# A change to a kernel

A Trainium2 kernel in raw Bass. Each change is traced through the code before it is run; then its result is given, and at the end why.

## The inputs

From the reference program:

~~~python
kernel_name = 'mk_adaln_d1_jaxref_r8_c0fe92'
~~~

The reference program's inputs, by name, type and shape:

~~~text
L0_attn_hidden_states: float32 [1, 2048, 512]
L0_attn_W_in: float32 [2048, 512]
L0_attn_conv_w: float32 [1024, 4]
L0_attn_conv_b: float32 [1024]
L0_attn_Wx: float32 [64, 1024]
L0_attn_dt_ln_w: float32 [32]
L0_attn_b_ln_w: float32 [16]
L0_attn_c_ln_w: float32 [16]
L0_attn_Wdt: float32 [1024, 32]
L0_attn_dt_bias: float32 [1024]
L0_attn_A: float32 [1024, 16]
L0_attn_D_param: float32 [1024]
L0_attn_W_out: float32 [512, 1024]
L0_ffn_W: float32 [512, 512]
L0_ffn_b: float32 [512]
L0_ffn_A: float32 [512, 32]
L0_ffn_Bmat: float32 [32, 512]
L0_ffn_LiMEs: float32 [8, 32]
L0_c: float32 [1, 512]
L0_wmod: float32 [512, 3072]
~~~

## The kernel

This version passes the check below. Parts that the changes do not touch are left out, as marked.

~~~python
import concourse.bass as bass
from concourse import mybir
from contextlib import ExitStack
L, H, D, NS, R, K = 2048, 512, 1024, 16, 32, 4
E, RANK = 8, 32
P = 128
T = 256
NC = L // T
TT = T // P
DB = D // P
KT = H // P
HB = DB // 2
PAIRS = DB // 2
ITEMS = 2 * NS
BANKS = 2 * ITEMS
RING = 4
SAVE_LAG = 3
EARLY = 8
LATE = 7
ADD_LAG = 2
USES = 8
GROUP = 2
SLOT_LOADS = NS // GROUP // 2
XP = R + 2 * NS
class Chunk:
    def __init__(self, k, turn, par):
        self.k, self.turn, self.par = k, turn, par
        self.links = {}
    def first(self):
        return isinstance(self.k, int) and self.k == 0
    def later(self, n):
        return not isinstance(self.k, int) or self.k >= n
def static(k):
    return Chunk(k, k // 2, k % 2)
def build(nc, x, w_in, conv_w, conv_b, w_x, dt_w, b_w, c_w, w_dt, dt_bias, a_neg, d_par, w_out,
          ffn_w, ffn_b, ffn_a, bmat, limes, limes_t, cond, wmod, out):
    f32 = mybir.dt.float32
    ALU = mybir.AluOpType
    ACT = mybir.ActivationFunctionType
    AX = mybir.AxisListType.X
    with ExitStack() as ctx:
        def sb(name, *shape):
            return ctx.enter_context(nc.sbuf_tensor(name, list(shape), f32))
        def bank(name):
            return ctx.enter_context(nc.psum_tensor(name, [P, 512], f32))
        def sem(name):
            return ctx.enter_context(nc.semaphore(name))
# ... lines 48 to 77 left out
        ub = sb("ub", P, DB, T)
# ... lines 79 to 92 left out
        delta = [sb(f"delta{i}", P, DB, T) for i in range(2)]
        du = [sb(f"du{i}", P, DB, T) for i in range(2)]
# ... lines 95 to 100 left out
        ge = [sb(f"ge{i}", P, 2, T) for i in range(2)]
# ... lines 102 to 120 left out
        b_dram = nc.dram_tensor("b_rows", [2, NS, T], f32, kind="Internal").ap()
        base_dram = nc.dram_tensor("base", [L, H], f32, kind="Internal").ap()
        z_dram = nc.dram_tensor("z", [NC * RANK, T], f32, kind="Internal").ap()
        stt = [bank(f"stt{i}") for i in range(2 * TT)]
        fp = [bank(f"fp{i}") for i in range(2)]
        bp = [bank(f"bp{i}") for i in range(2)]
        def nothing(c, p):
            pass
        def two(b):
            return (b if isinstance(b, bass.AP) else b[:, :]).rearrange("p (a t) -> p a t", a=2)
        w_loaded = [sem(f"w_loaded{i}") for i in range(4)]
        cond_loaded = sem("cond_loaded")
        mod_loaded = [sem(f"mod_loaded{i}") for i in range(2)]
        fa_pe = sem("fa_pe")
        fa_act = sem("fa_act")
        const_made = sem("const_made")
        cond_e = sem("cond_e")
        cond_u = sem("cond_u")
        cond_bc = sem("cond_bc")
        mod_full = sem("mod_full")
        mod_abs = sem("mod_abs")
        mod_made = sem("mod_made")
# ... lines 143 to 147 left out
        f_used = [sem(f"f_used{i}") for i in range(2)]
# ... lines 149 to 158 left out
        f_ln = sem("f_ln")
        f_du = sem("f_du")
# ... lines 161 to 164 left out
        f_glink = sem("f_glink")
        b_out = sem("b_out")
        brow_in = [sem(f"brow_in{i}") for i in range(2)]
        decay_ready = sem("decay_ready")
        scan_done = sem("scan_done")
        drive_ready = sem("drive_ready")
        carry_saved = sem("carry_saved")
        st_turned = sem("st_turned")
        y_added = sem("y_added")
        r_full = [sem(f"r_full{i}") for i in range(2)]
        r_used = [sem(f"r_used{i}") for i in range(2)]
        g_y = sem("g_y")
        g_cut = sem("g_cut")
        g_s = sem("g_s")
        g_alink = sem("g_alink")
        xr_in = sem("xr_in")
        r_var = sem("r_var")
        r_rstd = sem("r_rstd")
        r_xn = sem("r_xn")
        r_vlink = sem("r_vlink")
        r_alink = sem("r_alink")
# ... lines 186 to 194 left out
        GATE_USES = PAIRS // 2
        Y, ATTN, NORM, LIN, ADAPT = 0, 2, 3, 4, 5
        def before(c, use):
            last = isinstance(c.k, int) and c.k == NC - 1
            gates_between = 0 if last or use < NORM else 1 if use == NORM else 2
            return USES * c.k + GATE_USES + use + gates_between
        def before_gates(c, use):
            return use if c.first() else USES * c.k - 3 + 2 * use
        LEAST = -41.0
        N_VLINKS, N_ALINKS = 3, 1
        F_VLINKS, F_ALINKS, F_GLINKS = 18, 13, 4
        R_VLINKS, R_ALINKS, G_ALINKS = 5, 1, 2 * PAIRS
        class Links:
            def __init__(self, eng, s, per):
                self.eng, self.s, self.per = eng, s, per
            def __call__(self, c, ins, wait=True, n=None):
                if n is None:
                    n = c.links[self.s.name] = c.links.get(self.s.name, 0) + 1
                ins.then_inc(self.s, 1)
                if wait:
                    self.eng.wait_ge(self.s, self.per * c.k + n)
            def close(self, c):
                assert c.links[self.s.name] == self.per, (self.s.name, c.links[self.s.name])
        out_ready = sem("out_ready")
        spots = [delta[0], du[0], delta[1], du[1], acc[1], y]
        base_tiles = [b[:].rearrange("p a b -> p (a b)").rearrange("p (t h) -> p t h", t=4)
                      for b in (delta[0], delta[1], du[0], du[1])]
        w_all = [16 * 10, 16, 16, 16 * 7]
        TAIL_W, TAIL_WT = 19, 5
        wt_all = [ub[0:E, 2 * q:2 * q + 2, :].rearrange("p a b -> p (a b)") for q in range(4)]
        block = ctx.enter_context(nc.Block())
        def over_chunks(eng, front, scan, back, gates, setup=lambda p: None, scanned=lambda: None):
            def chunk(prev2, prev, c, nxt, nxt2):
                for p in range(ITEMS):
                    scan(c, p)
                    late(prev2, prev, p)
                    if prev is not None:
                        back(prev, p)
                    if nxt is not None:
                        front(nxt, p)
                    if nxt2 is not None and p >= ITEMS - EARLY:
                        front(nxt2, p - ITEMS)
                    gates(c, p)
            def late(prev2, prev, p):
                if prev2 is not None and p < LATE:
                    back(prev2, ITEMS + p)
                if prev is not None and p < LATE:
                    gates(prev, ITEMS + p)
            c0 = static(0)
            for p in range(-EARLY, ITEMS):
                front(c0, p)
                setup(p)
                if p >= ITEMS - EARLY:
                    front(static(1), p - ITEMS)
            def at(k):
                return static(k) if 0 <= k < NC else None
            def fixed(k):
                chunk(at(k - 2), at(k - 1), at(k), at(k + 1), at(k + 2))
            fixed(0)
            fixed(1)
            with eng.Fori(0, NC // 2 - 2) as m:
                for j in range(2):
                    chunk(*(Chunk(2 * m + i, m + i // 2, i % 2) for i in range(j, j + 5)))
            fixed(NC - 2)
            fixed(NC - 1)
            scanned()
            last = static(NC - 1)
            for p in range(ITEMS):
                late(static(NC - 2), last, p)
                back(last, p)
            for p in range(LATE):
                back(last, ITEMS + p)
        @block.sync
        def _(sp):
            def load(dst, src, s):
                sp.dma_start(dst, src).then_inc(s, 16)
            def value(e):
                return e if isinstance(e, int) else sp.snap(e)
            load(cnd[:], cond, cond_loaded)
            mods = wmod.rearrange("(k p) (j n) -> j p k n", p=P, j=6)
            for j in (0, 1):
                load(spots[j][:].rearrange("p a b -> p (a b)").rearrange("p (k n) -> p k n", k=KT),
                     mods[j], mod_loaded[0])
            for i in range(2):
                load(xt[i][:], x[0, i * T:(i + 1) * T, :].rearrange("(t p) h -> p t h", p=P), x_in[i])
            load(bw[:], b_w[None, :].broadcast_to([P, NS]), w_loaded[0])
            load(cwt[:], c_w[None, :].broadcast_to([P, NS]), w_loaded[0])
            for dst, src in ((dtw, dt_w), (an, a_neg), (cw, conv_w), (cb, conv_b), (dtb, dt_bias),
                             (dp, d_par), (wx, w_x), (wdt, w_dt)):
                load(dst[:], src, w_loaded[0])
            load(win[:, :, 0:D], w_in[:, :, 0:D], w_loaded[1])
            for j in (2, 3, 4, 5):
                load(spots[j][:].rearrange("p a b -> p (a b)").rearrange("p (k n) -> p k n", k=KT),
                     mods[j], mod_loaded[1])
            load(win[:, :, D:2 * D], w_in[:, :, D:2 * D], w_loaded[2])
            for dst, src in ((wout, w_out), (fw, ffn_w), (fa, ffn_a), (fb, ffn_b), (bm, bmat),
                             (lim, limes), (limt, limes_t)):
                load(dst[:], src, w_loaded[3])
            def front(c, p):
                if p == -8 and c.later(2):
                    if c.later(3):
                        at, done = value(c.k * T), value(before(Chunk(c.k - 3, 0, 0), NORM) + 1)
                        sp.wait_ge(r_full[1], done)
                    else:
                        at = c.k * T
                        sp.wait_ge(f_full[1], 1)
                    load(xt[c.par][:], x[0, bass.ds(at, T), :].rearrange("(t p) h -> p t h", p=P),
                         x_in[c.par])
                if p == 24:
                    sp.wait_ge(f_used[1], USES * c.k + 6)
                    load(b_dram[c.par], b_t[:], b_out)
            def scan(c, p):
                if p == 0:
                    rows(c, 0)
                    rows(c, 1)
                elif p % (2 * GROUP) == 0 and p + 2 * GROUP < ITEMS:
                    rows(c, p // (2 * GROUP) + 1)
            def rows(c, g):
                if g == 0:
                    sp.wait_ge(b_out, 16 * c.k + 16)
                if g >= 2 or c.later(1):
                    sp.wait_ge(drive_ready, ITEMS * c.k + 2 * GROUP * (g - 1))
                load(brow[g % 2][:], b_dram[c.par, GROUP * g:GROUP * (g + 1), :][None].broadcast_to([P, GROUP, T]),
                     brow_in[g % 2])
# ... lines 319 to 336 left out
            sp.wait_ge(z_free, 16 * NC + 16)
            sp.wait_ge(r_full[0], USES * NC)
            load(zall.rearrange("r (c t) -> r c t", c=NC), z_dram.rearrange("(c r) t -> r c t", c=NC), z_in)
            sp.wait_ge(base_out, 32 * NC)
# ... lines 341 to 345 left out
                load(out[0, q * 512:(q + 1) * 512, :].rearrange("(t p) h -> p t h", p=P), b, out_done)
            sp.wait_ge(out_done, 16 * len(base_tiles))
        @block.tensor
        def _(pe):
            def mm(o, a, b, start=True, stop=True):
                return nc.tensor.matmul(o, a, b, start=start, stop=stop)
            wm = [s[:].rearrange("p a b -> p (a b)").rearrange("p (k n) -> p k n", k=KT) for s in spots]
            def mod_columns(pieces):
                for g, j in enumerate(pieces):
                    for m in range(KT):
                        for q in range(KT):
                            last = mm(bp[0][:, g * KT + m:g * KT + m + 1], wm[j][:, q, m * P:(m + 1) * P],
                                      cnt[:, 1, q:q + 1], q == 0, q == KT - 1)
                last.then_inc(mod_full, 1)
            def mod_rows(j):
                for q in range(KT):
                    last = mm(bp[1][:, :], cbc[:, q, :], wm[j][:, q, :], q == 0, q == KT - 1)
                last.then_inc(mod_full, 1)
            pe.wait_ge(cond_u, 1)
            pe.wait_ge(mod_loaded[0], 16 * 2)
            mod_columns((0, 1))
            pe.wait_ge(const_made, 3)
            def setup(p):
                if p == 10:
                    pe.wait_ge(mod_loaded[1], 16 * 4)
                    mod_columns((3, 4))
                    pe.wait_ge(cond_bc, 1)
                    mod_rows(2)
                if p == 19:
                    pe.wait_ge(mod_made, 5)
                    mod_rows(5)
                if p == 23:
                    pe.wait_ge(w_loaded[3], w_all[3])
                    for q in range(KT):
                        last = nc.tensor.transpose(bp[0][0:RANK, q * P:(q + 1) * P], fa[:, q, :], ident[:])
                    last.then_inc(fa_pe, 1)
                if p == 27:
                    pe.wait_ge(fa_act, 1)
                    for q in range(KT):
                        last = mm(bp[0][:, q * E:(q + 1) * E], fa_t[:, q * P:(q + 1) * P], limt[:])
                    last.then_inc(fa_pe, 1)
            def free(c, b, u):
                if u or c.later(1):
                    pe.wait_ge(f_used[b], USES * c.k + u)
            def rfree(b, uses):
                if not isinstance(uses, int) or uses:
                    pe.wait_ge(r_used[b], uses)
            def start_sum(c, h, tt, u):
                free(c, tt, u)
                for j in range(HB):
                    last = mm(fp[tt][:, j * P:(j + 1) * P], ub[:, HB * h + j, tt * P:(tt + 1) * P],
                              diag_d[:, HB * h + j, :])
                last.then_inc(f_full[tt], 1)
            def front(c, p):
                if p == -2:
                    pe.wait_ge(f_xn, c.k + 1)
                    for b in range(2):
                        free(c, b, 0)
                        for j in range(2):
                            for tt in range(TT):
                                last = nc.tensor.transpose(
                                    two(fp[b])[:, j, tt * P:(tt + 1) * P],
                                    xt[c.par][:, tt, (2 * b + j) * P:(2 * b + j + 1) * P], ident[:])
                        last.then_inc(f_full[b], 1)
                if 2 <= p < 2 + DB:
                    i, j = divmod(p - 2, 2)
                    if p == 2:
                        pe.wait_ge(f_used[0], USES * c.k + 1)
                        pe.wait_ge(f_used[1], USES * c.k + 1)
                        if c.first():
                            pe.wait_ge(w_loaded[1], 16)
                    if j == 0:
                        free(c, i % 2, 1 + i // 2)
                    for q in range(KT):
                        last = mm(two(fp[i % 2])[:, j, :], win[:, q, (2 * i + j) * P:(2 * i + j + 1) * P],
                                  ht_in[c.par][:, q, :], q == 0, q == KT - 1)
                    if j:
                        last.then_inc(f_full[i % 2], 1)
                if p == 12:
                    pe.wait_ge(f_u, PAIRS * c.k + 2)
                    if c.first():
                        pe.wait_ge(folded, 1)
                    start_sum(c, 0, 0, 3)
                    start_sum(c, 0, 1, 3)
                if p == 15:
                    pe.wait_ge(f_u, PAIRS * c.k + PAIRS)
                    free(c, 0, 4)
                    for tt in range(TT):
                        for i in range(DB):
                            last = mm(fp[0][:, tt * XP:(tt + 1) * XP], ub[:, i, tt * P:(tt + 1) * P], wx[:, i, :],
                                      i == 0, i == DB - 1)
                    last.then_inc(f_full[0], 1)
                if p == 17:
                    start_sum(c, 1, 1, 4)
                if p == 18:
                    start_sum(c, 1, 0, 5)
                if p == 21:
                    pe.wait_ge(f_bc, c.k + 1)
                    free(c, 1, 5)
                    for tt in range(TT):
                        nc.tensor.transpose(fp[1][0:R, tt * P:(tt + 1) * P], dtn[:, tt, :], ident[:])
                        last = nc.tensor.transpose(fp[1][0:NS, T + tt * P:T + (tt + 1) * P], bn[:, tt, :], ident[:])
                    last.then_inc(f_full[1], 1)
                if p in (22, 23, 25, 27):
                    i = (22, 23, 25, 27).index(p)
                    b = i % 2
                    if i == 0:
                        pe.wait_ge(f_used[1], USES * c.k + 6)
                    free(c, b, 6 + i // 2)
                    for j in range(2):
                        last = mm(two(fp[b])[:, j, :], wdt[:, (2 * i + j) * P:(2 * i + j + 1) * P], dt_t[:])
                    last.then_inc(f_full[b], 1)
            def scan(c, p):
                item, h = ITEMS * c.k + p, p % 2
                pe.wait_ge(scan_done, item + 1)
                for tt in range(TT):
                    if p >= 2 or c.later(1):
                        pe.wait_ge(y_added, 2 * item + tt - 3)
                    for j in range(HB):
                        last = nc.tensor.transpose(stt[TT * h + tt][:, j * P:(j + 1) * P],
                                                   st[p % RING][:, j, 1 + tt * P:1 + (tt + 1) * P], ident[:])
                    last.then_inc(st_turned, 1)
            def back(c, p):
# ... lines 469 to 520 left out
                if p == 35:
# ... lines 522 to 524 left out
                    last.then_inc(r_full[1], 1)
            def gates(c, p):
                if c.first() and p == 18:
                    pe.wait_ge(fa_act, 2)
                    pe.wait_ge(mod_made, 6)
                if p in (18, 19, 20, 21, 25, 26, 28, 29):
                    i, j = divmod((18, 19, 20, 21, 25, 26, 28, 29).index(p), 2)
                    if c.first() and p == 18:
                        pe.wait_ge(w_loaded[2], 16)
                    if j == 0:
                        rfree(i % 2, before_gates(c, i // 2))
                    for q in range(KT):
                        last = mm(two(bp[i % 2])[:, j, :], win[:, q, D + (2 * i + j) * P:D + (2 * i + j + 1) * P],
                                  ht_in[c.par][:, q, :], q == 0, q == KT - 1)
                    if j:
                        last.then_inc(r_full[i % 2], 1)
            over_chunks(pe, front, scan, back, gates, setup)
            pe.wait_ge(t_link, TAIL_W)
            pe.wait_ge(f_used[0], USES * NC)
            pe.wait_ge(f_used[1], USES * NC)
            banks = [fp[0], fp[1], stt[2], stt[3]]
            for q in range(4):
# ... lines 547 to 562 left out
        def _(act):
            A = nc.scalar.activation
            nc.scalar.preload_act_table_set("natural_log_exp_and_others")
            act.wait_ge(cond_loaded, 16)
            A(cnt[:, 0, :], cnd[:], ACT.Exp, scale=-1.0).then_inc(cond_e, 1)
            def setup(p):
                if p == 0:
                    act.wait_ge(mod_made, 2)
                    act.wait_ge(w_loaded[0], w_all[0])
                if p in (15, 20):
                    g = (p - 15) // 5
                    act.wait_ge(mod_full, 3 + g)
                    A(gbc[:, g, :], bp[1][:, :], ACT.Abs).then_inc(mod_abs, 1)
                if p == 25:
                    act.wait_ge(fa_pe, 1)
                    act.wait_ge(mod_made, 6)
                    A(fa_t, bp[0][0:RANK, :], ACT.Copy).then_inc(fa_act, 1)
                if p == 30:
                    act.wait_ge(fa_pe, 2)
                    A(fw16[:, :, E:2 * E], bp[0][:, 0:KT * E].rearrange("p (a b) -> p a b", a=KT),
                      ACT.Copy).then_inc(fa_act, 1)
# ... lines 584 to 587 left out
            def front(c, p):
                k = c.k
                if p == -3:
                    act.wait_ge(f_var, k + 1)
                    nlink(c, A(frs[:, :, 0], fmv[:, :, 1], ACT.Ln), n=1)
                    A(frs[:, :, 0], frs[:, :, 0], ACT.Exp, scale=-0.5).then_inc(f_rstd, 1)
                if p in (1, 2):
                    b = p - 1
                    if c.later(2) and b == 0:
                        act.wait_ge(r_full[1], before_gates(static(k - 2) if isinstance(k, int) else
                                                            Chunk(k - 2, 0, 0), 1) + 1)
                    act.wait_ge(f_full[b], USES * k + 1)
                    for j in range(2):
                        q = 2 * b + j
                        last = A(ht_in[c.par][:, q, :], two(fp[b])[:, j, :], ACT.Identity,
                                 scale=mcol[:, 1, q:q + 1], bias=mcol[:, 0, q:q + 1])
                    last.then_inc(f_used[b], 1)
                if p in (5, 7, 9, 11):
                    i = (p - 5) // 2
                    act.wait_ge(f_full[i % 2], USES * k + 2 + i // 2)
                    if c.later(1):
                        act.wait_ge(f_conv, PAIRS * (k - 1) + i + 1)
                        act.wait_ge(f_du, PAIRS * (k - 1) + i + 1)
                        act.wait_ge(f_full[0], USES * (k - 1) + 6)
                    else:
                        act.wait_ge(const_made, 3)
                    A(upre[:, 2 * i:2 * i + 2, K - 1:], two(fp[i % 2]), ACT.Copy)
                    for j in range(2):
                        m = 2 * i + j
                        last = A(ub[:, m, :], two(fp[i % 2])[:, j, :], ACT.Identity, scale=cw[:, m, K - 1:K],
                                 bias=cb[:, m:m + 1])
                    last.then_inc(f_used[i % 2], 1)
                if p in (8, 10, 12, 14):
                    i = (p - 8) // 2
                    act.wait_ge(f_conv, PAIRS * k + i + 1)
                    flink(c, A(se[i % 2][:], se[i % 2][:], ACT.Exp, scale=-1.0))
                    flink(c, A(se[i % 2][:], se[i % 2][:], ACT.Ln, bias=1.0))
                    A(se[i % 2][:], se[i % 2][:], ACT.Exp, scale=-1.0).then_inc(f_s, 1)
                for at, h, tt, use in ((15, 0, 0, 3), (15, 0, 1, 3), (20, 1, 1, 4), (21, 1, 0, 5)):
                    if p == at:
                        act.wait_ge(f_full[tt], USES * k + use + 1)
                        A(acc[c.par][:, tt, h * 512:(h + 1) * 512], fp[tt][:, :], ACT.Copy).then_inc(f_used[tt], 1)
                if p == 19:
                    act.wait_ge(f_ms, k + 1)
                    flink(c, A(mr[:], ms[:], ACT.Ln))
                    A(mr[:], mr[:], ACT.Exp, scale=-0.5).then_inc(f_mrstd, 1)
                if p == 23:
                    act.wait_ge(f_full[1], USES * k + 6)
                    if c.later(1):
                        act.wait_ge(f_full[1], USES * k)
                        act.wait_ge(b_out, 16 * k)
                    A(dt_t[:], fp[1][0:R, 0:T], ACT.Copy)
                    A(b_t[:], fp[1][0:NS, T:2 * T], ACT.Copy).then_inc(f_used[1], 1)
                if p in (24, 26, 28, 29):
                    i = (24, 26, 28, 29).index(p)
                    b = i % 2
                    dl, e = delta[c.par], du[c.par]
                    act.wait_ge(f_full[b], USES * k + 7 + i // 2)
                    if c.later(2):
                        act.wait_ge(decay_ready, ITEMS * (k - 1))
                        act.wait_ge(drive_ready, ITEMS * (k - 1))
                    for j in range(2):
                        m = 2 * i + j
                        A(e[:, m, :], two(fp[b])[:, j, :], ACT.Abs, bias=dtb[:, m:m + 1])
                        last = A(dl[:, m, :], two(fp[b])[:, j, :], ACT.Relu, bias=dtb[:, m:m + 1])
                    last.then_inc(f_used[b], 1)
                    act.wait_ge(f_used[b], USES * k + 7 + i // 2)
                    s = slice(2 * i, 2 * i + 2)
                    flink(c, A(e[:, s, :], e[:, s, :], ACT.Exp, scale=-1.0))
                    A(e[:, s, :], e[:, s, :], ACT.Ln, bias=1.0).then_inc(f_ln, 1)
                if p == ITEMS - 1:
                    flink.close(c)
            def scan(c, p):
                n, h = divmod(p, 2)
                if c.first() and n == 0:
                    act.wait_ge(const_made, 3)
                if n == 0:
                    act.wait_ge(f_du, PAIRS * c.k + 2 * h + 2)
                if p >= 2 or c.later(1):
                    act.wait_ge(scan_done, ITEMS * c.k + p - 1)
                for j in range(HB):
                    m = HB * h + j
                    last = A(decay[h][:, j, 1:], delta[c.par][:, m, :], ACT.Exp, scale=an[:, n, m:m + 1])
                last.then_inc(decay_ready, 1)
            def back(c, p):
                k = c.k
                if p == 21:
                    act.wait_ge(r_var, k + 1)
                    rlink(c, A(brs[:, :, 0], bmv[:, :, 1], ACT.Ln))
                    A(brs[:, :, 0], brs[:, :, 0], ACT.Exp, scale=-0.5).then_inc(r_rstd, 1)
                if p in (25, 27):
                    b = (p - 25) // 2
# ... lines 680 to 693 left out
                if p == ITEMS - 1:
                    rlink.close(c)
            def gates(c, p):
                k = c.k
                if p in (21, 23, 28, 31):
                    i = (21, 23, 28, 31).index(p)
                    s = slice(2 * i, 2 * i + 2)
                    act.wait_ge(r_full[i % 2], before_gates(c, i // 2) + 1)
                    A(y[:, s, :], two(bp[i % 2]), ACT.Copy).then_inc(r_used[i % 2], 1)
                if p in (23, 30, 32, 34):
                    i = (23, 30, 32, 34).index(p)
                    act.wait_ge(g_cut, PAIRS * k + i + 1)
                    glink(c, A(ge[i % 2][:], ge[i % 2][:], ACT.Exp, scale=-1.0), n=2 * i + 1)
                    glink(c, A(ge[i % 2][:], ge[i % 2][:], ACT.Ln, bias=1.0), n=2 * i + 2)
                    A(ge[i % 2][:], ge[i % 2][:], ACT.Exp, scale=-1.0).then_inc(g_s, 1)
            over_chunks(act, front, scan, back, gates, setup)
            act.wait_ge(r_used[0], USES * NC)
            act.wait_ge(r_used[1], USES * NC)
            A(tw[0][:], hs[:], ACT.Abs, scale=odd[:]).then_inc(t_act, 1)
            A(tw[1][:], ds[:], ACT.Abs, scale=odd[:]).then_inc(t_act, 1)
            act.wait_ge(t_link, 8)
            A(tw[2][:], tw[2][:], ACT.Exp).then_inc(t_act, 1)
            act.wait_ge(t_link, 13)
            A(tw[3][:], tw[3][:], ACT.Exp, scale=-2.0).then_inc(t_act, 1)
            act.wait_ge(t_act, 4)
            A(tw[3][:], tw[3][:], ACT.Identity, bias=1.0).then_inc(t_act, 1)
            banks = [fp[0], fp[1], stt[2], stt[3]]
            for q in range(4):
# ... lines 722 to 724 left out
        def _(gp):
            G = nc.gpsimd
            G.memset(ident[:], 0.0).then_inc(setup_link, 1)
            G.memset(ones[:], 1.0).then_inc(const_made, 1)
            gp.wait_ge(setup_link, 1)
            G.affine_select(out=ident[:], in_=ident[:], compare_op=ALU.not_equal, fill=1.0, base=0,
                            pattern=[[-1, P]], channel_multiplier=1).then_inc(const_made, 1)
# ... lines 732 to 736 left out
            G.memset(carry[:], 0.0).then_inc(const_made, 1)
            gp.wait_ge(const_made, 3)
            gp.wait_ge(w_loaded[0], w_all[0])
            for i in range(DB):
                G.tensor_scalar(diag_d[:, i, :], ident[:], dp[:, i:i + 1], 1.0, ALU.mult, ALU.mult)
            G.tensor_scalar(wdt[:], wdt[:], dtw[:], 1.0, ALU.mult, ALU.mult).then_inc(folded, 1)
            glink = Links(gp, f_glink, F_GLINKS)
            def fold(p):
                if p == 15:
                    gp.wait_ge(w_loaded[3], w_all[3])
                    G.tensor_copy(fw16[:, :, 0:E], fw[:, :, 0:E])
                    G.tensor_copy(fb16[:, 0:E], fb[:, 0:E]).then_inc(folded, 1)
                if 16 <= p < 20:
                    if p == 16:
                        gp.wait_ge(mod_made, 6)
                    s = slice(2 * (p - 16), 2 * (p - 16) + 2)
                    G.tensor_tensor(wout[:, s, :], wout[:, s, :], gbc[:, 0:1, :].broadcast_to([P, 2, H]), ALU.mult)
                if 20 <= p < 22:
                    if p == 20:
                        gp.wait_ge(folded, 2)
                    s = slice(2 * (p - 20), 2 * (p - 20) + 2)
                    G.tensor_tensor(fw[:, s, :], fw[:, s, :], gbc[:, 1:2, :].broadcast_to([P, 2, H]), ALU.mult)
                if p == 22:
                    G.tensor_tensor(fb[:], fb[:], gbc[0:1, 1, :], ALU.mult)
                    G.tensor_tensor(bm[:], bm[:], gbc[0:RANK, 1, :], ALU.mult).then_inc(folded, 1)
            def front(c, p):
                if p in (9, 11, 13, 15):
                    i = (p - 9) // 2
                    s = slice(2 * i, 2 * i + 2)
                    gp.wait_ge(f_s, PAIRS * c.k + i + 1)
                    G.tensor_tensor(ub[:, s, :], ub[:, s, :], se[i % 2][:], ALU.mult).then_inc(f_u, 1)
                if p in (26, 28, 30, 31):
                    i = (26, 28, 30, 31).index(p)
                    s = slice(2 * i, 2 * i + 2)
                    gp.wait_ge(f_ln, PAIRS * c.k + i + 1)
                    glink(c, G.tensor_tensor(delta[c.par][:, s, :], delta[c.par][:, s, :], du[c.par][:, s, :], ALU.add))
                    G.tensor_tensor(du[c.par][:, s, :], delta[c.par][:, s, :], ub[:, s, :],
                                    ALU.mult).then_inc(f_du, 1)
                if p == ITEMS - 1:
                    glink.close(c)
            def scan(c, p):
                n, h = divmod(p, 2)
                item = ITEMS * c.k + p
                if n % GROUP == 0 and h == 0:
                    g = n // GROUP
                    gp.wait_ge(brow_in[g % 2], 16 * SLOT_LOADS * c.k + 16 * (g // 2) + 16)
                if n == 0:
                    gp.wait_ge(f_du, PAIRS * c.k + 2 * h + 2)
                w = st[p % RING]
                if p >= RING or c.later(1):
                    gp.wait_ge(st_turned, 2 * item - 6)
                    gp.wait_ge(carry_saved, item - 3)
                if p >= SAVE_LAG or c.later(1):
                    gp.wait_ge(scan_done, item - SAVE_LAG + 1)
                G.tensor_tensor(w[:, :, 1:], du[c.par][:, HB * h:HB * (h + 1), :],
                                brow[(n // GROUP) % 2][:, n % GROUP:n % GROUP + 1, :].broadcast_to([P, HB, T]),
                                ALU.mult)
                G.tensor_copy(w[:, :, 0], carry[:, n, HB * h:HB * (h + 1)]).then_inc(drive_ready, 1)
                if p >= SAVE_LAG or c.later(1):
                    m, g = divmod((p - SAVE_LAG) % ITEMS, 2)
                    G.tensor_copy(carry[:, m, HB * g:HB * (g + 1)],
                                  st[(p - SAVE_LAG) % RING][:, :, T]).then_inc(carry_saved, 1)
                if c.first():
                    fold(p)
            over_chunks(gp, front, scan, nothing, nothing)
            gp.wait_ge(t_link, 2)
            G.partition_all_reduce(tmr[:], tmx[:], P, bass.bass_isa.ReduceOp.max).then_inc(t_red, 1)
        @block.vector
        def _(dve):
            V = nc.vector
            steps = [0]
            def link0(ins):
                steps[0] += 1
                ins.then_inc(setup_v, 1)
                dve.wait_ge(setup_v, steps[0])
# ... lines 812 to 821 left out
            def columns(g):
                mv = bp[0][:, 0:2 * KT].rearrange("p (g m) -> p g m", g=2)
                V.tensor_copy(mcol[:, g:g + 2, :], mv).then_inc(mod_made, 1)
                dve.wait_ge(mod_made, 1 if g == 0 else 3)
                V.tensor_scalar(mcol[:, g + 1, :], mcol[:, g + 1, :], 1.0, None, ALU.add).then_inc(mod_made, 1)
            def setup(p):
                if p == -2:
                    dve.wait_ge(mod_full, 1)
                    columns(0)
                if p == 14:
                    dve.wait_ge(mod_full, 2)
                    columns(2)
                if p in (16, 21):
                    g = (p - 16) // 5
                    dve.wait_ge(mod_abs, g + 1)
                    sign = ge[1]
                    V.tensor_scalar(gbc[:, g, :], gbc[:, g, :], 0.25, None, ALU.max)
                    link0(V.tensor_scalar(sign[:], two(bp[1]), 0.0, 2.0, ALU.is_ge, ALU.mult))
                    V.scalar_tensor_tensor(two(gbc[:, g, :]), sign[:], -1.0, two(gbc[:, g, :]), ALU.add,
                                           ALU.mult).then_inc(mod_made, 1)
            nlink = Links(dve, n_vlink, N_VLINKS)
            flink = Links(dve, f_vlink, F_VLINKS)
            rlink = Links(dve, r_vlink, R_VLINKS)
            def front(c, p):
                k = c.k
                if p == -5:
                    dve.wait_ge(x_in[c.par], 16 * c.turn + 16)
                    V.bn_stats(fst[:, 0, :], xt[c.par][:, 0, :])
                    nlink(c, V.bn_stats(fst[:, 1, :], xt[c.par][:, 1, :]), n=1)
                    V.memset(unused[:], 0.0)
                    V.bn_aggr(fmv[:, 0, :], fst[:, 0, :])
                    nlink(c, V.bn_aggr(fmv[:, 1, :], fst[:, 1, :]), n=2)
                    V.tensor_scalar(fmv[:, :, 1], fmv[:, :, 1], 1e-5, None, ALU.add).then_inc(f_var, 1)
                if p == -3:
                    dve.wait_ge(f_rstd, k + 1)
# ... lines 857 to 862 left out
                if 5 <= p < 5 + DB:
                    i, j = divmod(p - 5, 2)
                    m = 2 * i + j
                    if j == 0:
                        dve.wait_ge(f_used[i % 2], USES * k + 2 + i // 2)
                        if c.first() and i == 0:
                            dve.wait_ge(w_loaded[0], w_all[0])
                        if i >= 2 or c.later(1):
                            dve.wait_ge(f_u, PAIRS * k + i - 1)
                    for q in range(K - 1):
                        ins = V.scalar_tensor_tensor(ub[:, m, :], upre[:, m, q:q + T], cw[:, m, q:q + 1], ub[:, m, :],
# ... lines 874 to 882 left out
                if p == 17:
                    dve.wait_ge(f_full[0], USES * k + 5)
                    V.tensor_copy(ssm[:], fp[0][:, 0:TT * XP].rearrange("p (a b) -> p a b", a=TT)).then_inc(f_used[0], 1)
                    dve.wait_ge(f_used[0], USES * k + 5)
                    flink(c, V.tensor_tensor(ssq[:], ssm[:], ssm[:], ALU.mult))
                    V.reduce_sum(ms[:, :, 0], ssq[:, :, 0:R], AX)
                    flink(c, V.reduce_sum(ms[:, :, 1:3], ssq[:, :, R:].rearrange("p a (g b) -> p a g b", g=2), AX))
                    V.tensor_scalar(ms[:, :, 0], ms[:, :, 0], 1.0 / R, 1e-6, ALU.mult, ALU.add)
                    V.tensor_scalar(ms[:, :, 1:3], ms[:, :, 1:3], 1.0 / NS, 1e-6, ALU.mult, ALU.add).then_inc(f_ms, 1)
                if p == 20:
                    dve.wait_ge(f_mrstd, k + 1)
                    if c.later(1):
                        dve.wait_ge(f_full[1], USES * (k - 1) + 6)
                    if c.later(2):
                        dve.wait_ge(y_added, BANKS * (k - 1))
                    for tt in range(TT):
                        V.tensor_scalar(dtn[:, tt, :], ssm[:, tt, 0:R], mr[:, tt, 0:1], None, ALU.mult)
                        V.scalar_tensor_tensor(bn[:, tt, :], ssm[:, tt, R:R + NS], mr[:, tt, 1:2], bw[:],
                                               ALU.mult, ALU.mult)
                        last = V.scalar_tensor_tensor(cn[c.par][:, tt, :], ssm[:, tt, R + NS:], mr[:, tt, 2:3],
                                                      cwt[:], ALU.mult, ALU.mult)
                    last.then_inc(f_bc, 1)
                    flink.close(c)
            def add_states(k, par, n, h):
                item = ITEMS * k + 2 * n + h
                for tt in range(TT):
                    dve.wait_ge(st_turned, 2 * item + tt + 1)
                    if n:
                        dve.wait_ge(y_added, 2 * item + tt - 3)
                    else:
                        dve.wait_ge(f_used[tt], USES * k + 4 + (0 if h == 0 else 2 - tt))
                        dve.wait_ge(f_bc, k + 1)
                    o = acc[par][:, tt, h * 512:(h + 1) * 512]
                    V.scalar_tensor_tensor(o, stt[TT * h + tt][:, :], cn[par][:, tt, n:n + 1], o, ALU.mult,
                                           ALU.add).then_inc(y_added, 1)
            def scan(c, p):
                n, h = divmod(p, 2)
                item = ITEMS * c.k + p
                dve.wait_ge(drive_ready, item + 1)
                dve.wait_ge(decay_ready, item + 1)
                w = st[p % RING][:].rearrange("p a t -> p (a t)")
                V.tensor_tensor_scan(w, decay[h][:].rearrange("p a t -> p (a t)"), w, 0.0, ALU.mult,
                                     ALU.add).then_inc(scan_done, 1)
                if p >= ADD_LAG:
                    add_states(c.k, c.par, *divmod(p - ADD_LAG, 2))
                elif c.later(1):
                    add_states(c.k - 1, 1 - c.par, *divmod(p - ADD_LAG + ITEMS, 2))
            def back(c, p):
                k = c.k
                if 7 <= p < 7 + PAIRS:
                    i = p - 7
                    dve.wait_ge(r_full[i % 2], before(c, Y + i // 2) + 1)
                    dve.wait_ge(g_y, PAIRS * k + i + 1)
                    s = slice(2 * i, 2 * i + 2)
                    V.tensor_tensor(y[:, s, :], two(bp[i % 2]), y[:, s, :], ALU.mult).then_inc(r_used[i % 2], 1)
                if p in (15, 19):
                    tt = (p - 15) // 4
                    if tt == 0:
                        dve.wait_ge(xr_in, 16 * k + 16)
                    dve.wait_ge(r_full[tt], before(c, ATTN) + 1)
                    V.tensor_tensor(xr[:, tt, :], bp[tt][:, :], xr[:, tt, :], ALU.add).then_inc(r_used[tt], 1)
                    dve.wait_ge(r_used[tt], before(c, ATTN) + 1)
                    rlink(c, V.bn_stats(bst[:, tt, :], xr[:, tt, :]), tt == 1)
                    if tt:
                        V.memset(unused[:], 0.0)
                        for t2 in range(TT):
                            rlink(c, V.bn_aggr(bmv[:, t2, :], bst[:, t2, :]), t2 == TT - 1)
                        V.tensor_scalar(bmv[:, :, 1], bmv[:, :, 1], 1e-5, None, ALU.add).then_inc(r_var, 1)
                if p == 21:
                    dve.wait_ge(r_rstd, k + 1)
# ... lines 953 to 955 left out
                                               brs[:, tt, 1:2], ALU.mult, ALU.add)
                    last.then_inc(r_xn, 1)
                if p in (32, 34):
                    tt = (p - 32) // 2
                    dve.wait_ge(r_full[tt], before(c, LIN) + 1)
                    V.tensor_tensor(xr[:, tt, :], bp[tt][:, :], xr[:, tt, :], ALU.add).then_inc(r_used[tt], 1)
                if p == ITEMS - 1:
                    rlink.close(c)
            def gates(c, p):
                if c.first() and p == 21:
                    dve.wait_ge(fa_pe, 2)
                if p in (21, 23, 29, 32):
                    i = (21, 23, 29, 32).index(p)
                    s = slice(2 * i, 2 * i + 2)
                    dve.wait_ge(r_used[i % 2], before_gates(c, i // 2) + 1)
                    if i >= 2 or c.later(1):
                        dve.wait_ge(g_y, PAIRS * c.k + i - 1)
                    V.tensor_scalar(ge[i % 2][:], y[:, s, :], LEAST, None, ALU.max).then_inc(g_cut, 1)
                if p in (24, 31, 33, 35):
                    i = (24, 31, 33, 35).index(p)
                    s = slice(2 * i, 2 * i + 2)
                    dve.wait_ge(g_s, PAIRS * c.k + i + 1)
                    V.tensor_tensor(y[:, s, :], y[:, s, :], ge[i % 2][:], ALU.mult).then_inc(g_y, 1)
            def scanned():
                for p in range(ITEMS - ADD_LAG, ITEMS):
                    add_states(NC - 1, 1, *divmod(p, 2))
            over_chunks(dve, front, scan, back, gates, setup, scanned)
            t = [0]
            def tl(ins):
                t[0] += 1
                ins.then_inc(t_link, 1)
                dve.wait_ge(t_link, t[0])
            def each(v):
                return v[:, :, None].broadcast_to([P, lt, E])
# ... lines 990 to 1024 left out
            for i in range(lt):
                dve.wait_ge(t_pe, 8 + i + 1)
                o = base_tiles[i // 4][:, i % 4, :]
                V.tensor_tensor(o, banks[i % 4][:, :], o, ALU.add).then_inc(out_ready, 1)
INS = ["x", "w_in", "conv_w", "conv_b", "w_x", "dt_w", "b_w", "c_w", "w_dt", "dt_bias", "a_neg", "d_par", "w_out",
       "ffn_w", "ffn_b", "ffn_a", "bmat", "limes", "limes_t", "cond", "wmod"]
def kernel(**inputs):
# ... lines 1032 to 1035 left out
    def tiles(a):
        return a.reshape(a.shape[0] // P, P, -1).transpose(1, 0, 2)
    def column(a):
        return a.reshape(-1, P).T
    at = "L0_attn_"
# ... lines 1041 to 1065 left out
    for name in INS:
        a = np.ascontiguousarray(data[name])
        arrays[name] = a
        args.append(nc.dram_tensor(name, a.shape, mybir.dt.from_np(a.dtype), kind="ExternalInput").ap())
    out = nc.dram_tensor("out", (1, L, H), mybir.dt.float32, kind="ExternalOutput").ap()
# ... lines 1071 to 1074 left out
~~~

## The check

Each version is built for the chip and then run in the instruction-level simulator with its race detector on. The run must end, and the outputs must be finite and agree with the reference within bounds. A version can fail by a data race, a semaphore race, a deadlock, NaN or inf, wrong values, a read of memory that it has not written, or a refusal by the build. The simulator fills memory that was never written with NaN and refuses most reads of bytes that still belong to an earlier tile. The race detector takes semaphore waits and drains, with what follows from them, as order. Queue order serves between TensorE's matmuls and transposes, except in the row-tile case below; on another engine it does not order a compute instruction's write after an earlier compute instruction's read, whatever the distance. It also counts as data races, when nothing orders them, two engines on one PSUM bank and 32-partition quadrant, reads included; two matmuls from different row tiles of one tiling mode into one bank and quadrant; and two Pool instructions in which different Q7 cores both read or both write the same 16 partitions, the cores being counted from each operand's start partition. A wait on an engine's compute instruction covers its earlier compute instructions. Most reads of SBUF or PSUM bytes last written under another tensor's name are refused, padding included.

## Change 1, to the kernel above

~~~diff
--- before.py
+++ after.py
@@ -130,7 +130,7 @@
             return (b if isinstance(b, bass.AP) else b[:, :]).rearrange("p (a t) -> p a t", a=2)
         w_loaded = [sem(f"w_loaded{i}") for i in range(4)]
         cond_loaded = sem("cond_loaded")
-        mod_loaded = [sem(f"mod_loaded{i}") for i in range(2)]
+        mod_loaded = [sem(f"mod_loaded{i}") for i in range(3)]
         fa_pe = sem("fa_pe")
         fa_act = sem("fa_act")
         const_made = sem("const_made")
@@ -173,7 +173,7 @@
         y_added = sem("y_added")
         r_full = [sem(f"r_full{i}") for i in range(2)]
         r_used = [sem(f"r_used{i}") for i in range(2)]
-        g_y = sem("g_y")
+        gated = [sem(f"gated{i}") for i in range(2)]
         g_cut = sem("g_cut")
         g_s = sem("g_s")
         g_alink = sem("g_alink")
@@ -222,6 +222,15 @@
         w_all = [16 * 10, 16, 16, 16 * 7]
         TAIL_W, TAIL_WT = 19, 5
         wt_all = [ub[0:E, 2 * q:2 * q + 2, :].rearrange("p a b -> p (a b)") for q in range(4)]
+        def scan_inputs(ops, eng, link, c, p):
+            for i, at in enumerate((27, 29, 31, 31)):
+                if p == at:
+                    s = slice(2 * i, 2 * i + 2)
+                    eng.wait_ge(f_ln, PAIRS * c.k + i + 1)
+                    link(c, ops.tensor_tensor(delta[c.par][:, s, :], delta[c.par][:, s, :], du[c.par][:, s, :],
+                                              ALU.add))
+                    ops.tensor_tensor(du[c.par][:, s, :], delta[c.par][:, s, :], ub[:, s, :],
+                                      ALU.mult).then_inc(f_du, 1)
         block = ctx.enter_context(nc.Block())
         def over_chunks(eng, front, scan, back, gates, setup=lambda p: None, scanned=lambda: None):
             def chunk(prev2, prev, c, nxt, nxt2):
@@ -274,7 +283,7 @@
             mods = wmod.rearrange("(k p) (j n) -> j p k n", p=P, j=6)
             for j in (0, 1):
                 load(spots[j][:].rearrange("p a b -> p (a b)").rearrange("p (k n) -> p k n", k=KT),
-                     mods[j], mod_loaded[0])
+                     mods[j], mod_loaded[j])
             for i in range(2):
                 load(xt[i][:], x[0, i * T:(i + 1) * T, :].rearrange("(t p) h -> p t h", p=P), x_in[i])
             load(bw[:], b_w[None, :].broadcast_to([P, NS]), w_loaded[0])
@@ -285,7 +294,7 @@
             load(win[:, :, 0:D], w_in[:, :, 0:D], w_loaded[1])
             for j in (2, 3, 4, 5):
                 load(spots[j][:].rearrange("p a b -> p (a b)").rearrange("p (k n) -> p k n", k=KT),
-                     mods[j], mod_loaded[1])
+                     mods[j], mod_loaded[2])
             load(win[:, :, D:2 * D], w_in[:, :, D:2 * D], w_loaded[2])
             for dst, src in ((wout, w_out), (fw, ffn_w), (fa, ffn_a), (fb, ffn_b), (bm, bmat),
                              (lim, limes), (limt, limes_t)):
@@ -352,6 +361,8 @@
             wm = [s[:].rearrange("p a b -> p (a b)").rearrange("p (k n) -> p k n", k=KT) for s in spots]
             def mod_columns(pieces):
                 for g, j in enumerate(pieces):
+                    if j < 2:
+                        pe.wait_ge(mod_loaded[j], 16)
                     for m in range(KT):
                         for q in range(KT):
                             last = mm(bp[0][:, g * KT + m:g * KT + m + 1], wm[j][:, q, m * P:(m + 1) * P],
@@ -362,13 +373,13 @@
                     last = mm(bp[1][:, :], cbc[:, q, :], wm[j][:, q, :], q == 0, q == KT - 1)
                 last.then_inc(mod_full, 1)
             pe.wait_ge(cond_u, 1)
-            pe.wait_ge(mod_loaded[0], 16 * 2)
             mod_columns((0, 1))
             pe.wait_ge(const_made, 3)
             def setup(p):
                 if p == 10:
-                    pe.wait_ge(mod_loaded[1], 16 * 4)
+                    pe.wait_ge(mod_loaded[2], 16 * 4)
                     mod_columns((3, 4))
+                if p == 16:
                     pe.wait_ge(cond_bc, 1)
                     mod_rows(2)
                 if p == 19:
@@ -569,8 +580,8 @@
                 if p == 0:
                     act.wait_ge(mod_made, 2)
                     act.wait_ge(w_loaded[0], w_all[0])
-                if p in (15, 20):
-                    g = (p - 15) // 5
+                if p in (17, 20):
+                    g = (p - 17) // 3
                     act.wait_ge(mod_full, 3 + g)
                     A(gbc[:, g, :], bp[1][:, :], ACT.Abs).then_inc(mod_abs, 1)
                 if p == 25:
@@ -638,10 +649,16 @@
                         act.wait_ge(b_out, 16 * k)
                     A(dt_t[:], fp[1][0:R, 0:T], ACT.Copy)
                     A(b_t[:], fp[1][0:NS, T:2 * T], ACT.Copy).then_inc(f_used[1], 1)
+                dl, e = delta[c.par], du[c.par]
+                if p in (25, 27, 29, 30):
+                    i = (25, 27, 29, 30).index(p)
+                    act.wait_ge(f_used[i % 2], USES * k + 7 + i // 2)
+                    s = slice(2 * i, 2 * i + 2)
+                    flink(c, A(e[:, s, :], e[:, s, :], ACT.Exp, scale=-1.0))
+                    A(e[:, s, :], e[:, s, :], ACT.Ln, bias=1.0).then_inc(f_ln, 1)
                 if p in (24, 26, 28, 29):
                     i = (24, 26, 28, 29).index(p)
                     b = i % 2
-                    dl, e = delta[c.par], du[c.par]
                     act.wait_ge(f_full[b], USES * k + 7 + i // 2)
                     if c.later(2):
                         act.wait_ge(decay_ready, ITEMS * (k - 1))
@@ -651,10 +668,6 @@
                         A(e[:, m, :], two(fp[b])[:, j, :], ACT.Abs, bias=dtb[:, m:m + 1])
                         last = A(dl[:, m, :], two(fp[b])[:, j, :], ACT.Relu, bias=dtb[:, m:m + 1])
                     last.then_inc(f_used[b], 1)
-                    act.wait_ge(f_used[b], USES * k + 7 + i // 2)
-                    s = slice(2 * i, 2 * i + 2)
-                    flink(c, A(e[:, s, :], e[:, s, :], ACT.Exp, scale=-1.0))
-                    A(e[:, s, :], e[:, s, :], ACT.Ln, bias=1.0).then_inc(f_ln, 1)
                 if p == ITEMS - 1:
                     flink.close(c)
             def scan(c, p):
@@ -765,14 +778,9 @@
                     s = slice(2 * i, 2 * i + 2)
                     gp.wait_ge(f_s, PAIRS * c.k + i + 1)
                     G.tensor_tensor(ub[:, s, :], ub[:, s, :], se[i % 2][:], ALU.mult).then_inc(f_u, 1)
-                if p in (26, 28, 30, 31):
-                    i = (26, 28, 30, 31).index(p)
-                    s = slice(2 * i, 2 * i + 2)
-                    gp.wait_ge(f_ln, PAIRS * c.k + i + 1)
-                    glink(c, G.tensor_tensor(delta[c.par][:, s, :], delta[c.par][:, s, :], du[c.par][:, s, :], ALU.add))
-                    G.tensor_tensor(du[c.par][:, s, :], delta[c.par][:, s, :], ub[:, s, :],
-                                    ALU.mult).then_inc(f_du, 1)
-                if p == ITEMS - 1:
+                if not c.first():
+                    scan_inputs(G, gp, glink, c, p)
+                if p == ITEMS - 1 and not c.first():
                     glink.close(c)
             def scan(c, p):
                 n, h = divmod(p, 2)
@@ -798,7 +806,13 @@
                                   st[(p - SAVE_LAG) % RING][:, :, T]).then_inc(carry_saved, 1)
                 if c.first():
                     fold(p)
-            over_chunks(gp, front, scan, nothing, nothing)
+            def gates(c, p):
+                if p in (ITEMS + 5, ITEMS + 6):
+                    i = p - ITEMS - 3
+                    s = slice(2 * i, 2 * i + 2)
+                    gp.wait_ge(g_s, PAIRS * c.k + i + 1)
+                    G.tensor_tensor(y[:, s, :], y[:, s, :], ge[i % 2][:], ALU.mult).then_inc(gated[1], 1)
+            over_chunks(gp, front, scan, nothing, gates)
             gp.wait_ge(t_link, 2)
             G.partition_all_reduce(tmr[:], tmx[:], P, bass.bass_isa.ReduceOp.max).then_inc(t_red, 1)
         @block.vector
@@ -831,8 +845,8 @@
                 if p == 14:
                     dve.wait_ge(mod_full, 2)
                     columns(2)
-                if p in (16, 21):
-                    g = (p - 16) // 5
+                if p in (18, 21):
+                    g = (p - 18) // 3
                     dve.wait_ge(mod_abs, g + 1)
                     sign = ge[1]
                     V.tensor_scalar(gbc[:, g, :], gbc[:, g, :], 0.25, None, ALU.max)
@@ -841,6 +855,7 @@
                                            ALU.mult).then_inc(mod_made, 1)
             nlink = Links(dve, n_vlink, N_VLINKS)
             flink = Links(dve, f_vlink, F_VLINKS)
+            dlink = Links(dve, f_glink, F_GLINKS)
             rlink = Links(dve, r_vlink, R_VLINKS)
             def front(c, p):
                 k = c.k
@@ -903,6 +918,8 @@
                                                       cwt[:], ALU.mult, ALU.mult)
                     last.then_inc(f_bc, 1)
                     flink.close(c)
+                if c.first():
+                    scan_inputs(V, dve, dlink, c, p)
             def add_states(k, par, n, h):
                 item = ITEMS * k + 2 * n + h
                 for tt in range(TT):
@@ -932,7 +949,7 @@
                 if 7 <= p < 7 + PAIRS:
                     i = p - 7
                     dve.wait_ge(r_full[i % 2], before(c, Y + i // 2) + 1)
-                    dve.wait_ge(g_y, PAIRS * k + i + 1)
+                    dve.wait_ge(gated[i // 2], 2 * k + i % 2 + 1)
                     s = slice(2 * i, 2 * i + 2)
                     V.tensor_tensor(y[:, s, :], two(bp[i % 2]), y[:, s, :], ALU.mult).then_inc(r_used[i % 2], 1)
                 if p in (15, 19):
@@ -962,20 +979,22 @@
                 if p == ITEMS - 1:
                     rlink.close(c)
             def gates(c, p):
-                if c.first() and p == 21:
+                if c.first() and p == 20:
                     dve.wait_ge(fa_pe, 2)
                 if p in (21, 23, 29, 32):
                     i = (21, 23, 29, 32).index(p)
                     s = slice(2 * i, 2 * i + 2)
                     dve.wait_ge(r_used[i % 2], before_gates(c, i // 2) + 1)
-                    if i >= 2 or c.later(1):
-                        dve.wait_ge(g_y, PAIRS * c.k + i - 1)
+                    if i >= 2:
+                        dve.wait_ge(gated[0], 2 * c.k + i - 1)
+                    elif c.later(1):
+                        dve.wait_ge(gated[1], 2 * c.k + i - 1)
                     V.tensor_scalar(ge[i % 2][:], y[:, s, :], LEAST, None, ALU.max).then_inc(g_cut, 1)
-                if p in (24, 31, 33, 35):
-                    i = (24, 31, 33, 35).index(p)
+                if p in (24, 31):
+                    i = (24, 31).index(p)
                     s = slice(2 * i, 2 * i + 2)
                     dve.wait_ge(g_s, PAIRS * c.k + i + 1)
-                    V.tensor_tensor(y[:, s, :], y[:, s, :], ge[i % 2][:], ALU.mult).then_inc(g_y, 1)
+                    V.tensor_tensor(y[:, s, :], y[:, s, :], ge[i % 2][:], ALU.mult).then_inc(gated[0], 1)
             def scanned():
                 for p in range(ITEMS - ADD_LAG, ITEMS):
                     add_states(NC - 1, 1, *divmod(p, 2))
~~~

### Trace

**Step 1, the hunks in order.**
- `mod_loaded` grows from 2 to 3 semaphores. `g_y` becomes `gated[0..1]`.
- New helper `scan_inputs` touches delta, du, ub, `f_ln`, the link semaphore and `f_du`, at p = 27, 29, 31, 31.
- Sync: pieces 0 and 1 signal their own `mod_loaded[j]`; pieces 2 to 5 signal `mod_loaded[2]`.
- PE: the waits move into `mod_columns`; `mod_rows(2)` (bank bp[1]) moves from p 10 to p 16.
- ACT: the gbc Abs moves from 15 to 17. Exp/Ln on du leave the p 24, 26, 28, 29 block for 25, 27, 29, 30.
- Pool: chunk 0 no longer does delta/du; new `gates` writes y for i = 2, 3.
- DVE: gbc sign moves from 16 to 18; `dlink` on `f_glink`; chunk 0 runs `scan_inputs`; gate waits use `gated`; the y multiply stays only for i = 0, 1; the `fa_pe` wait moves from 21 to 20.

**Step 2, mod_loaded.** `if j < 2: pe.wait_ge(mod_loaded[j], 16)` covers one load per semaphore. Pieces 3 and 4 are read after `pe.wait_ge(mod_loaded[2], 16 * 4)`, which needs all four loads, so no partial count can satisfy it. Pieces 2 and 5 come later on the PE queue. The three indices exist.

**Step 3, bp[1] and the moved row piece.** Does the later `mod_rows(2)` collide or stall? `mod_full` order stays 1, 2, 3, 4. PE at setup 16 gives 3; ACT at 17 waits 3 and reads bp[1]; DVE at 18 waits `mod_abs` 1, reads bp[1] and makes `mod_made` 5 after 2 + 2 from `columns`. PE at 19 waits 5 before rewriting bp[1]. Both readers precede the rewrite. ACT at 20 waits `mod_full` 4, with `g = (20 - 17) // 3 = 1`; DVE at 21 gives g = 1 and `mod_made` 6.

For stalls: PE up to 16 needs `f_u` 4 (Pool 15, from ACT 14), none of which needs row 2. PE front(17) and front(18) need ACT 15 and DVE 17, both before the new waits. DVE 17 needs PE 15. No cycle forms. The maker of `cond_bc` is in left-out lines; its wait only moved later.

**Step 4, `sign = ge[1]`.** The write at 21 follows a read at 18 on DVE, which queue order does not cover. `dve.wait_ge(mod_abs, 2)` closes it: ACT 20 waited `mod_full` 4, and PE 19 waited `mod_made` 5, the increment of that reader. The read at 21 against the gate write of ge[1] at (chunk 0, p 23): `dve.wait_ge(fa_pe, 2)` at p 20 follows PE 27, ACT 25 and `mod_made` 6. Ordered. PE finishes `fa_pe` in its startup loop, so moving the wait one item earlier cannot stall.

**Step 5, the delayed ACT Exp/Ln.** For i = 0..3, Abs/Relu come at 24, 26, 28, 29 and Exp/Ln at 25, 27, 29, 30. At p 29 the upper block runs first with i = 2: `f_used[0]` ≥ 8k + 8, incremented at 28. Then Abs/Relu for i = 3 at 29 make `f_used[1]` 8k + 8, which p 30 waits on. No wait precedes its own increment. The slices differ by i. The `flink` count is 8 + 1 + 4 = 13 = `F_ALINKS`, closed at 31. `dl, e` are set before both uses.

**Step 6, chunk 0 delta/du on DVE.** Does DVE see finished operands? `eng.wait_ge(f_ln, i + 1)` covers Ln and the earlier Relu on ACT. ub was last written by Pool with `f_u`, and DVE itself waits only for `f_u` 2. However, DVE 17 waits `f_full[0]` 5, issued by PE after `f_u` 4, so ub is complete. The add is followed by the link wait before du is overwritten and delta read.

Timing: DVE 27 needs ACT 25; DVE 29 needs ACT 27; DVE 31 needs ACT 29 and 30. ACT 29 also runs front(1,-3), needing `f_var` from DVE 27's front(1,-5), which lies after `f_ln` 1 only. DVE's front(1,-3) needs ACT 29. ACT 30's setup needs `fa_pe` 2, PE 27. No cycle.

**Step 7, shared semaphores.** `f_glink` and `f_du` now have two incrementing engines. Could a wait be met by the wrong one? DVE takes `f_glink` to 1..4, waiting each time, and then raises `f_du` to 4. Pool's scan(0, 1) does `gp.wait_ge(f_du, 4)`, long before its first increment in front(1, 27), which goes to 5. `self.per * c.k + n` = 4 + 1 agrees. Symbolic k gives `first()` False, so chunks 1 to 7 go to Pool and close with 4 = `F_GLINKS`. DVE never closes `dlink`, which trips no assertion.

**Step 8, consumers after the move.** ACT chunk 1 overwrites ub slice i after `f_du` i + 1, hence after DVE's read. DVE's own later conv write to ub follows that ACT write through `f_used`. ACT's chunk 2 rewrite of delta[0]/du[0] waits `decay_ready` and `drive_ready` 32, whose producers waited on `f_du`. The Pool wait removed for chunk 0 was `f_ln`; Pool reads du there only after `f_du` 2 or 4.

Steady state: Pool 27, 29, 31, 31 wait on ACT 25, 27, 29, 30. ACT scan 30 needs DVE items to 28, which need Pool scan 28, already issued. No wait loops back.

**Step 9, gate multiply on Pool.** Pool p = 37, 38 gives `i = p - ITEMS - 3` = 2, 3; `late` reaches them at items 5 and 6 < `LATE`, in the tail loop too. `g_s` 4k + 3 and 4k + 4 come from ACT at 32 and 34, fed by DVE cuts at 29 and 32. DVE back at 9, 10 waits `gated[1]` 2k + 1, 2k + 2; Pool at items 5, 6 needs nothing from DVE 9. For i = 0, 1, DVE waits `gated[0]` 2k + 1, 2k + 2.

Operands are f32 SBUF starting at partition 0, legal for Pool, which the Trainium skill bars from PSUM; each Q7 core stays on its own partitions.

**Step 10, reuse of ge and y.** A cut with i = 2 waits `gated[0]` 2k + 1; i = 3 waits 2k + 2. For k = 1, i = 0 waits `gated[1]` 1 and i = 1 waits 2, exactly chunk 0's Pool multiplies with ge[0] and ge[1]. At k = 7 the values are 13 and 14, consistent. DVE's read of y in the cut precedes Pool's write through `g_cut` → ACT → `g_s`. Pool's y write reaches DVE back through `gated[1]`, then PE through `r_used`; the PE lines reading y are partly left out. The next ACT copy into y follows `r_full`.

**Step 11, left-out uses.** Any `g_y` in the left-out back lines cannot be checked; the printed uses are all replaced. No buffer grows.

**Step 12, weighing.** No fault was found. The riskiest new access is Pool's in-place write of y while DVE reads it; `dve.wait_ge(gated[i // 2], 2 * k + i % 2 + 1)` closes it. Next is `f_du` with two producers, closed by Pool's wait for 4. The forecast is a pass, with the residual risk in lines not printed.

Verdict before the run: it passes the check (chance of passing: 89 in 100).

### Result

The version passed the check.

## Why change 1 passed

A near version failed with a semaphore race:

~~~text
SemaphoreRace: DVE (I-12553) waits for semaphore $156 g_y >= 30, which can be met by DVE (I-12536) (incremented it to 30) and also by Pool (I-8837) (incremented it to 31): on hardware the wait may pass after either.
~~~

From that version to this one:

~~~diff
--- before.py
+++ after.py
@@ -174,5 +174,5 @@
         r_full = [sem(f"r_full{i}") for i in range(2)]
         r_used = [sem(f"r_used{i}") for i in range(2)]
-        g_y = sem("g_y")
+        gated = [sem(f"gated{i}") for i in range(2)]
         g_cut = sem("g_cut")
         g_s = sem("g_s")
@@ -812,5 +812,5 @@
                     s = slice(2 * i, 2 * i + 2)
                     gp.wait_ge(g_s, PAIRS * c.k + i + 1)
-                    G.tensor_tensor(y[:, s, :], y[:, s, :], ge[i % 2][:], ALU.mult).then_inc(g_y, 1)
+                    G.tensor_tensor(y[:, s, :], y[:, s, :], ge[i % 2][:], ALU.mult).then_inc(gated[1], 1)
             over_chunks(gp, front, scan, nothing, gates)
             gp.wait_ge(t_link, 2)
@@ -950,5 +950,5 @@
                     i = p - 7
                     dve.wait_ge(r_full[i % 2], before(c, Y + i // 2) + 1)
-                    dve.wait_ge(g_y, PAIRS * k + i + 1)
+                    dve.wait_ge(gated[i // 2], 2 * k + i % 2 + 1)
                     s = slice(2 * i, 2 * i + 2)
                     V.tensor_tensor(y[:, s, :], two(bp[i % 2]), y[:, s, :], ALU.mult).then_inc(r_used[i % 2], 1)
@@ -986,6 +986,8 @@
                     s = slice(2 * i, 2 * i + 2)
                     dve.wait_ge(r_used[i % 2], before_gates(c, i // 2) + 1)
-                    if i >= 2 or c.later(1):
-                        dve.wait_ge(g_y, PAIRS * c.k + i - 1)
+                    if i >= 2:
+                        dve.wait_ge(gated[0], 2 * c.k + i - 1)
+                    elif c.later(1):
+                        dve.wait_ge(gated[1], 2 * c.k + i - 1)
                     V.tensor_scalar(ge[i % 2][:], y[:, s, :], LEAST, None, ALU.max).then_inc(g_cut, 1)
                 if p in (24, 31):
@@ -993,5 +995,5 @@
                     s = slice(2 * i, 2 * i + 2)
                     dve.wait_ge(g_s, PAIRS * c.k + i + 1)
-                    V.tensor_tensor(y[:, s, :], y[:, s, :], ge[i % 2][:], ALU.mult).then_inc(g_y, 1)
+                    V.tensor_tensor(y[:, s, :], y[:, s, :], ge[i % 2][:], ALU.mult).then_inc(gated[0], 1)
             def scanned():
                 for p in range(ITEMS - ADD_LAG, ITEMS):
~~~

The fragile place is the gate multiply on y, now split between DVE (i = 0, 1) and Pool (i = 2, 3). In the near version both engines incremented `g_y`. In chunk 7, `PAIRS * c.k + i - 1` with i = 3 is 30, so the failing wait is likely the cut for i = 3; the back wait with i = 1 is also 30, and the message does not say which.

It names DVE I-12536 raising the count to 30 and Pool I-8837 raising it to 31. Pool's i = 2 multiply waits only for `g_s`, which does not wait for DVE's i = 1 multiply to finish. Pool's increment could therefore arrive first and supply the 30, and the cut could rewrite `ge[1]` while i = 1 still reads it (not run).

The rule, from the message, is that different unordered increments must not each be able to meet one wait that does not need them all. Here `gated[0]` is incremented only by DVE and `gated[1]` only by Pool. The cut for i = 3 waits `gated[0]` for 2·7 + 2 = 16, which only DVE's second multiply of chunk 7 supplies. The kernel before the change used `g_y` safely because DVE made every increment.

`f_glink` and `f_du` also change producer. They stay sound because Pool's scan waits for `f_du` 4, DVE's last, before Pool increments either.

On a chip. No chip run of this version is shown, and a pass in the simulator leaves that open.

The trace in hindsight. The forecast was right. Steps 9 and 10 decided it: they followed y and ge through `gated`, and their values hold on recount, such as 1 and 2 for chunk 1 and 13 and 14 for k = 7. Neither step says that each `gated` semaphore has one incrementing engine, which is what the near version lacked. Step 7 asked that question, but only for `f_glink` and `f_du`. Step 3's producer of `cond_bc`, step 10's PE readers of y and step 11's doubt about `g_y` rested on left-out lines; the pass settles them for the simulator.

To carry over. When part of a repeated operation moves to another engine, check for every wait on its completion semaphore whether each increment that it does not count is ordered after that wait or after the increments that it counts; if not, give each engine its own semaphore and recount the wait values.
